# A change to a kernel

A Trainium2 kernel in raw Bass. Each change is traced through the code before it is run; then its result is given, and at the end why.

## The inputs

The reference program's inputs, by name, type and shape:

~~~text
x: float32 [32, 96, 32, 32]
L0_conv_ln1_w: float32 [96]
L0_conv_ln1_b: float32 [96]
L0_conv_ln2_w: float32 [96]
L0_conv_ln2_b: float32 [96]
L0_conv_in_proj_w: float32 [384, 96]
L0_conv_conv_f_w: float32 [192, 1, 4]
L0_conv_conv_f_b: float32 [192]
L0_conv_xproj_f_w: float32 [38, 192]
L0_conv_dtproj_f_w: float32 [192, 6]
L0_conv_dtproj_f_b: float32 [192]
L0_conv_A_f_log: float32 [192, 16]
L0_conv_D_f: float32 [192]
L0_conv_conv_b_w: float32 [192, 1, 4]
L0_conv_conv_b_b: float32 [192]
L0_conv_xproj_b_w: float32 [38, 192]
L0_conv_dtproj_b_w: float32 [192, 6]
L0_conv_dtproj_b_b: float32 [192]
L0_conv_A_b_log: float32 [192, 16]
L0_conv_D_b: float32 [192]
L0_conv_out_proj_w: float32 [96, 192]
L0_conv_dw1_w: float32 [96, 1, 3, 3, 3]
L0_conv_dw1_b: float32 [96]
L0_conv_pw1_w: float32 [384, 96]
L0_conv_pw1_b: float32 [384]
L0_conv_dw2_w: float32 [384, 1, 3, 3, 3]
L0_conv_dw2_b: float32 [384]
L0_conv_pw2_w: float32 [96, 384]
L0_conv_pw2_b: float32 [96]
L1_conv_W_in: float32 [96, 384]
L1_conv_b_in: float32 [384]
L1_conv_w_dw: float32 [192, 1, 3, 3]
L1_conv_b_dw: float32 [192]
L1_conv_A_log: float32 [768, 16]
L1_conv_Dp: float32 [768]
L1_conv_W_x: float32 [768, 38]
L1_conv_W_delta: float32 [6, 768]
L1_conv_b_delta: float32 [768]
L1_conv_ln_g: float32 [192]
L1_conv_ln_b: float32 [192]
L1_conv_W_out: float32 [192, 96]
L2_attn_w1: float32 [192, 96]
L2_attn_bn1_gamma: float32 [192]
L2_attn_bn1_beta: float32 [192]
L2_attn_bn1_mean: float32 [192]
L2_attn_bn1_var: float32 [192]
L2_attn_r: float32 [192, 192]
L2_attn_i: float32 [192, 192]
L2_attn_rb: float32 [192]
L2_attn_ib: float32 [192]
L2_attn_w2: float32 [96, 192]
L2_attn_bn2_gamma: float32 [96]
L2_attn_bn2_beta: float32 [96]
L2_attn_bn2_mean: float32 [96]
L2_attn_bn2_var: float32 [96]
L2_ffn_W1: float32 [384, 96]
L2_ffn_b1: float32 [384]
L2_ffn_W2: float32 [96, 384]
L2_ffn_b2: float32 [96]
L3_attn_w1: float32 [192, 96]
L3_attn_bn1_gamma: float32 [192]
L3_attn_bn1_beta: float32 [192]
L3_attn_bn1_mean: float32 [192]
L3_attn_bn1_var: float32 [192]
L3_attn_r: float32 [192, 192]
L3_attn_i: float32 [192, 192]
L3_attn_rb: float32 [192]
L3_attn_ib: float32 [192]
L3_attn_w2: float32 [96, 192]
L3_attn_bn2_gamma: float32 [96]
L3_attn_bn2_beta: float32 [96]
L3_attn_bn2_mean: float32 [96]
L3_attn_bn2_var: float32 [96]
L3_ffn_W1: float32 [384, 96]
L3_ffn_b1: float32 [384]
L3_ffn_W2: float32 [96, 384]
L3_ffn_b2: float32 [96]
~~~

## The kernel

This version passes the check below. Parts that the changes do not touch are left out, as marked.

~~~python
from contextlib import ExitStack
import math
import numpy as np
import concourse.bass as bass
from concourse import mybir
F32 = mybir.dt.float32
F16 = mybir.dt.float16
BF16 = mybir.dt.bfloat16
F8 = mybir.dt.float8e5
I32 = mybir.dt.int32
ALU = mybir.AluOpType
ACT = mybir.ActivationFunctionType
AX = mybir.AxisListType
IMAGES, C, HW, SIDE = 32, 96, 1024, 32
HALF = 512
FRAMES = 8
SEQS = IMAGES // FRAMES
DI = 192
DLOW, DHIGH = 128, 64
N = 16
# ... lines 21 to 26 left out
def nth(k):
    return k + 1 + LEAD
def one(ap, i):
    return ap[bass.ds(i, 1)].rearrange("a p n -> (a p) n")
class Room:
    def __init__(self, nc, stage, stack):
        self.nc, self.stage, self.stack, self.taken = nc, stage, stack, []
    def sb(self, name, shape, dt=F32):
        return self.stack.enter_context(self.nc.sbuf_tensor(f"{self.stage}_{name}", shape, dt))
    def ps(self, name, shape, dt=F32):
        return self.stack.enter_context(self.nc.psum_tensor(f"{self.stage}_{name}", shape, dt))
    def dma_sem(self, name):
        self.taken.append(self.stack.enter_context(self.nc.semaphore(f"{self.stage}_{name}")))
        return self.taken[-1]
    def step_sems(self, *names):
        dma, made = list(self.taken), [self.dma_sem(name) for name in names]
        with self.nc.Block() as block:
            @block.sync
            def _(sp):
                for s in dma + made:
                    sp.sem_clear(s)
                for s in made:
                    sp.sem_inc(s, LEAD)
        return made
# ... lines 51 to 54 left out
def turns(eng, turn, before, after, unroll=UNROLL, count=IMAGES):
# ... lines 56 to 96 left out
        s_in = [r.dma_sem(f"in{s}") for s in range(SEQS)]
        s_out = [[r.dma_sem(f"out{p}{q}") for q in range(4)] for p in range(2)]
        mean, cent, sqr, var, lnv, rstd, scl, xnd, proj, evac, const, passed = r.step_sems(
            "mean", "cent", "sqr", "var", "lnv", "rstd", "scl", "xnd", "proj", "evac", "const", "passed")
# ... lines 101 to 217 left out
def l0_scan_inputs(nc, back, xmp, w, us, dls, duts, bts, crows, ident):
# ... lines 219 to 221 left out
    BLOCKS = HW // 128
# ... lines 223 to 225 left out
    with ExitStack() as stack:
# ... lines 227 to 234 left out
        bt = r.sb("bt", [128, 2, 2 * BLOCKS * N])
        cw = r.sb("cw", [128, T, 5]); wx = r.sb("wx", [128, T, XD]); wd = r.sb("wd", [128, DI])
        idt = r.sb("id", [128, 128])
        px = r.ps("px", [XD, HW]); pd = r.ps("pd", [128, 2, HW]); pt = r.ps("pt", [128, HW])
        s_w = r.dma_sem("w")
        s_in = [r.dma_sem(f"in{p}") for p in range(2)]
        s_u = [r.dma_sem(f"u{p}") for p in range(UNROLL)]
        s_c = [r.dma_sem(f"c{p}") for p in range(2)]
        s_bt = [r.dma_sem(f"bt{p}") for p in range(2)]
        s_dl = [r.dma_sem(f"dl{p}") for p in range(2)]
        s_du = [r.dma_sem(f"du{p}") for p in range(2)]
        const, taps, conv, silu, xd, dtc, btm, btc, dtm, absd, expd, lnd, sumd, dud, dutm, dutc, passed = r.step_sems(
# ... lines 247 to 253 left out
        with nc.Block() as block:
# ... lines 255 to 304 left out
            def _(dve):
# ... lines 306 to 308 left out
                def turn(k, s):
                    p = s % 2
                    def convolve(j):
# ... lines 312 to 318 left out
                        for t in range(T):
                            if j == 0:
                                ins = dve.tensor_scalar(u[:, v, t, :], tap(t, p, 0), cw[:, t, 0:1], cw[:, t, 4:5],
                                                        ALU.mult, ALU.add)
                            else:
                                dve.wait_ge(taps, nth(11 * (k + 2) + 3 * j + t - 3))
                                ins = dve.scalar_tensor_tensor(out=u[:, v, t, :], in0=tap(t, p, j), scalar=cw[:, t, j:j + 1],
# ... lines 326 to 455 left out
def l0_out_proj(nc, x, ysf, ysb, zs, w, xm, n2):
    with ExitStack() as stack:
        r = Room(nc, "l0out", stack)
        yf, yb, z = (r.sb(n, [128, SEQS, 2, HW]) for n in ("yf", "yb", "z"))
# ... lines 460 to 465 left out
        s_in = [r.dma_sem(f"in{s}") for s in range(SEQS)]
        s_xm = [r.dma_sem(f"xm{s}") for s in range(2)]
        s_n = [r.dma_sem(f"n{s}") for s in range(2)]
        const, zeroed, ysum, gate, proj, resid, mean, cent, sqr, var, lnv, rstd, scl, xnd, passed = r.step_sems(
# ... lines 470 to 589 left out
def banded_conv(nc, stage, tile_of, frame_of, weights, bias, taps_w, steps, per_step, deep, func):
# ... lines 591 to 627 left out
    with ExitStack() as stack:
# ... lines 629 to 647 left out
        zeroed, cleared, turned, mm, evac, back, first, made, added, tapd, merged, done = r.step_sems(
# ... lines 649 to 668 left out
        with nc.Block() as block:
# ... lines 670 to 754 left out
            def _(pe):
                for u in range(UNITS):
                    x = xin[:, u % 2, :, :, :]
                    pe.wait_ge(turned, nth(T * u + T - 1))
                    for n in range(32):
# ... lines 760 to 766 left out
                        sums = pc[:, q // 2 % 4, q % 2, :, :, :]
# ... lines 768 to 884 left out
            def _(dve):
# ... lines 886 to 917 left out
                ins, outs = T, -T
# ... lines 919 to 964 left out
        s_in = [r.dma_sem(f"in{s}") for s in range(2)]
# ... lines 966 to 1005 left out
def l1_in_proj(nc, g2, xm, w, x0, xx, zs):
    TILES = HID // 128
    OUTS = ((0, 128), (128, 128), (256, 128), (384, 64))
    with ExitStack() as stack:
# ... lines 1010 to 1018 left out
        s_in = [r.dma_sem(f"in{s}") for s in range(2)]
        s_x = [r.dma_sem(f"x{s}") for s in range(2)]
        s_out = [r.dma_sem(f"out{q}") for q in range(4)]
        const, back, resid, summed, mean, neg, cent, sqd, var, lnv, rstd, xnd, proj, evac, evacd, passed = r.step_sems(
# ... lines 1023 to 1028 left out
        with nc.Block() as block:
# ... lines 1030 to 1086 left out
            def _(pe):
                pe.wait_ge(s_w, ready)
                def turn(k, s):
# ... lines 1090 to 1106 left out
                    if there(k + 2):
# ... lines 1108 to 1112 left out
                        mm.then_inc(back, 1)
# ... lines 1114 to 1116 left out
                    if there(k + 2):
                        pe.wait_ge(summed, nth(k + 2))
# ... lines 1119 to 1122 left out
            def _(act):
                act.wait_ge(s_w, ready)
                act.wait_ge(const, nth(0))
                def turn(k, s):
                    p, o = s % 2, (s + 1) % 2
                    if there(k + 1):
                        act.wait_ge(cent, nth(k + 1))
                        act.wait_ge(var, nth(k - 1))
                        act.wait_ge(summed, nth(k + 1))
# ... lines 1132 to 1136 left out
                        act.activation(stats[:, o, RSTD:RSTD + 1], stats[:, o, LNV:LNV + 1], ACT.Exp, scale=-0.5).then_inc(rstd, 1)
                    if there(k + 2):
# ... lines 1139 to 1141 left out
                        act.activation(sq[:, p, :], xo[:, p, :], ACT.Copy, accum_out=stats[:, p, SUM:SUM + 1]).then_inc(summed, 1)
# ... lines 1143 to 1149 left out
def l1_scan_inputs(nc, u1, w, dls, duts, bts, crows, ident):
    T, HT = 6, 3
    BLOCKS = HW // 128
    U_OF = (0, 0, 1)
    DU, TURN, OUT = 3, 4, 5
    with ExitStack() as stack:
# ... lines 1156 to 1162 left out
        bt = r.sb("bt", [128, 2, BLOCKS * N])
        wx = r.sb("wx", [128, T, 128]); wsum = r.sb("wsum", [128, 4, 128]); wd = r.sb("wd", [128, T, 128])
        idt = r.sb("id", [128, 128])
        px = r.ps("px", [128, HW]); pd = r.ps("pd", [128, 2, HW]); pt = r.ps("pt", [128, HW])
        s_w = r.dma_sem("w")
        s_in = [r.dma_sem(f"in{s}") for s in range(UNROLL)]
        s_c = [r.dma_sem(f"c{s}") for s in range(2)]
        s_bt = [r.dma_sem(f"bt{s}") for s in range(2)]
        s_dl = [r.dma_sem(f"dl{t}") for t in range(T)]
        s_du = [r.dma_sem(f"du{g}") for g in range(2)]
        const, wsummed, xd, dtc, btm, btc, dtm, plus, absd, expd, lnd, sumd, dud, dutm, dutc, passed = r.step_sems(
# ... lines 1174 to 1177 left out
        def back(k, t, lag):
# ... lines 1179 to 1183 left out
        with nc.Block() as block:
            @block.sync
            def _(sp):
# ... lines 1187 to 1190 left out
                def turn(k, s):
                    for t in range(T):
                        m, v = back(k, t, 3)
                        if there(m):
                            sp.wait_ge(sumd, nth(T * m + v))
                            sp.sem_inc(passed, 1)
                            sp.dma_start(one(dls[:, v], m), dl[:, v, :]).then_inc(s_dl[v], 16)
                        m, v = back(k, t, 6)
                        if v % HT == HT - 1 and there(m):
                            g = v // HT
                            sp.wait_ge(dutc, nth(T * m + v))
                            sp.sem_inc(passed, 1)
                            sp.dma_start(one(duts[:, g], m), dut[:, g, :, :].rearrange("p b c -> p (b c)"))\
                              .then_inc(s_du[g], 16)
                        if t == 3 and there(k + 1):
                            p = (s + 1) % 2
                            sp.wait_ge(dtc, nth(k + 1))
                            sp.sem_inc(passed, 1)
                            sp.dma_start(one(crows, k + 1), dts[N:2 * N, p, :]).then_inc(s_c[p], 16)
                            sp.wait_ge(dud, nth(T * (k - 1) + T - 1))
                            sp.sem_inc(passed, 1)
                            if there(k + 3):
                                load(k + 3, s + 3)
                        if t == 5 and there(k + 1):
                            p = (s + 1) % 2
                            sp.wait_ge(btc, nth(k + 1))
                            sp.sem_inc(passed, 1)
                            sp.dma_start(one(bts, k + 1), bt[:, p, :]).then_inc(s_bt[p], 16)
# ... lines 1219 to 1221 left out
                for s in range(2):
                    sp.wait_ge(s_c[s], 16 * IMAGES // 2)
                    sp.wait_ge(s_bt[s], 16 * IMAGES // 2)
# ... lines 1225 to 1236 left out
            def _(dve):
# ... lines 1238 to 1240 left out
                for g in range(2):
                    dve.tensor_tensor(wsum[:, 2 * g, :], wx[:, HT * g, :], wx[:, HT * g + 1, :], ALU.add).then_inc(wsummed, 1)
                    dve.tensor_copy(wsum[:, 2 * g + 1, :], wx[:, HT * g + 2, :]).then_inc(wsummed, 1)
                def turn(k, s):
                    for t in range(T):
                        if there(k):
# ... lines 1247 to 1252 left out
                            dve.wait_ge(expd, nth(q - 3))
                            dve.scalar_tensor_tensor(out=ab[:, t % 3, :], in0=dl[:, t, :], scalar=-2.0,
                                                     in1=pd[:, t % 2, :], op0=ALU.mult, op1=ALU.add).then_inc(absd, 1)
# ... lines 1256 to 1263 left out
            def _(pe):
# ... lines 1265 to 1267 left out
                def turn(k, s):
# ... lines 1269 to 1292 left out
                    def turn_b():
                        pe.wait_ge(dtc, nth(k + 1))
                        for b in range(BLOCKS):
                            mm = pe.matmul(px[:, b * N:(b + 1) * N], dts[:, p, b * 128:(b + 1) * 128], idt[:, 0:N],
                                           start=True, stop=True)
                        mm.then_inc(btm, 1)
                    for t in range(T):
                        m, v = back(k, t, TURN)
                        if there(m):
                            turn_du(m, v)
                        m, v = back(k, t, -2)
# ... lines 1304 to 1311 left out
            def _(act):
# ... lines 1313 to 1315 left out
                def turn(k, s):
# ... lines 1317 to 1323 left out
                    for t in range(T):
                        m, v = back(k, t, OUT)
                        if there(m):
                            g = v // HT
                            act.wait_ge(dutm, nth(T * m + v))
                            act.wait_ge(s_du[g], m * 16)
                            act.activation(dut[:, g, :, (v % HT) * 128:(v % HT + 1) * 128],
                                           pt[:, :].rearrange("p (b c) -> p b c", b=BLOCKS), ACT.Copy).then_inc(dutc, 1)
                        if there(k):
# ... lines 1333 to 1335 left out
                            act.activation(ln[:, t % 3, :], ab[:, t % 3, :], ACT.Exp).then_inc(expd, 1)
                            act.wait_ge(expd, nth(q))
# ... lines 1338 to 1340 left out
                        if t == 4 and there(k + 1):
                            act.wait_ge(btm, nth(k + 1))
                            act.wait_ge(s_bt[p], (k + 1 - p) * 8)
                            act.activation(bt[:, p, :], px[:, 0:BLOCKS * N], ACT.Copy).then_inc(btc, 1)
                turns(act, turn, 1, 1)
def l1_scans(nc, dls, u1, duts, bts, crows, ys, alog, skip, ident, s_sum):
    T, HT = 6, 3
# ... lines 1348 to 1358 stand in the diff
        u = r.sb("u", [128, 2, HW])
        dut = r.sb("dut", [128, 2, BLOCKS, HT * 128])
        bt = r.sb("bt", [128, 2, BLOCKS, N])
        cc = r.sb("cc", [128, 4, HW])
        dm = r.sb("dm", [128, 2, SCALED, HT * 128])
        da = r.sb("da", [128, 3, HW]); h = [r.sb(f"h{t}", [128, ring, HW]) for t, ring in enumerate(RINGS)]
        pa, pb = (r.sb(n, [128, 2, HW]) for n in ("pa", "pb"))
# ... lines 1366 to 1386 stand in the diff
            body(0, True, False)
            with eng.Fori(1, IMAGES - 1) as b:
                body(b, False, False)
            body(IMAGES - 1, False, True)
        with nc.Block() as block:
            @block.sync
            def _(sp):
                load_all(sp, s_w, consts)
# ... lines 1395 to 1407 stand in the diff
                    sp.dma_start(cc[:, rnd % 4:rnd % 4 + 1, :],
                                 crows[bass.ds(b + rnd // ROUNDS, 1), rnd % N, :].partition_broadcast(128))\
                      .then_inc(s_cc[rnd % 4], 16)
                def store(b):
                    for j, rows, fin in ((1, slice(0, DHIGH), finb), (0, slice(0, DLOW), fina)):
                        sp.wait_ge(fin, nth(b))
                        sp.sem_inc(passed, 1)
                        sp.dma_start(one(ys[:, j, rows], b), yo[rows, j * HW:j * HW + HW]).then_inc(s_y[j], 16)
                def body(b, first, final):
                    for rnd in range(ROUNDS):
                        if not (final and rnd + 3 >= ROUNDS):
                            spread_c(b, rnd + 3)
# ... lines 1420 to 1431 stand in the diff
                images(sp, body)
                store(IMAGES - 1)
                for j in range(2):
                    sp.wait_ge(s_y[j], 16 * IMAGES + 16)
            @block.gpsimd
            def _(pool):
# ... lines 1438 to 1444 stand in the diff
                    pool.tensor_tensor(prods[:, rnd % 2, way], source, cc[:, rnd % 4, :], ALU.mult).then_inc(made, 1)
                def high(b, rnd):
                    pool.wait_ge(scan, nth(b * STEPS + rnd * HT + 2))
# ... lines 1448 to 1454 stand in the diff
                        issue_sum(b, rnd)
                        high(b, rnd)
                        if not (first and rnd == 0):
                            low(*((b, rnd - 1) if rnd else (b - 1, ROUNDS - 1)))
                images(pool, body)
                low(IMAGES - 1, ROUNDS - 1)
            @block.tensor
            def _(pe):
                pe.wait_ge(s_w, ready)
                def turn(b, s):
                    rnd, j = s // HT, s % HT
                    half, n = rnd // N, rnd % N
                    pe.wait_ge(scan, nth(b * STEPS + s - 2))
                    pe.wait_ge(diagd, nth(b * N + (N - 1 if half else n)))
                    for blk in range(SCALED, BLOCKS):
                        pe.matmul(pd[:, s % 2, blk * 128:blk * 128 + 128], dut[:, half, blk, j * 128:j * 128 + 128],
                                  bd[:, n, blk - SCALED, :], start=True, stop=True)
                    for made, blocks in zip((multlo, multhi), HALF_OF):
                        pe.wait_ge(made, nth(b * ROUNDS + rnd))
                        for blk in blocks:
                            mm = pe.transpose(pd[:, s % 2, blk * 128:blk * 128 + 128],
                                              dm[:, rnd % 2, blk, j * 128:j * 128 + 128], idt[:, :])
                    mm.then_inc(trd, 1)
                def add_y(b, rnd, prods, made, target, done, fin):
                    pe.wait_ge(made, nth(b * ROUNDS + rnd))
                    if rnd == 0:
                        pe.wait_ge(fin, nth(b - 1))
                    for blk in range(BLOCKS):
                        mm = pe.matmul(target[:, blk * 128:blk * 128 + 128], prods[:, rnd % 2, blk * 128:blk * 128 + 128], idt[:, :],
                                       start=(rnd == 0 and blk % 4 == 0), stop=(rnd == ROUNDS - 1), is_transpose=True,
                                       skip_group_check=True)
                    mm.then_inc(done, 1)
                def add_b(b, rnd):
# ... lines 1488 to 1493 stand in the diff
                    for blk in range(BLOCKS):
                        for fold in range(2):
                            at = blk * 128 + fold * DHIGH
                            mm = pe.matmul(py[:, 1, blk * 128:blk * 128 + 128], yo[:, HW + at:HW + at + 128], idt[:, :],
                                           start=(blk % 4 == 0 and fold == 0), stop=(fold == 1), is_transpose=True,
                                           skip_group_check=True)
                    mm.then_inc(backb, 1)
                def back_a(b):
                    pe.wait_ge(helda, nth(b))
                    for blk in range(BLOCKS):
                        mm = pe.matmul(py[:, 0, blk * 128:blk * 128 + 128], yo[:, blk * 128:blk * 128 + 128], idt[:, :],
                                       start=(blk % 4 == 0), stop=True, is_transpose=True, skip_group_check=True)
                    mm.then_inc(backa, 1)
                def body(b, first, final):
                    for s in range(STEPS):
                        rnd, j = s // HT, s % HT
                        if not (final and s + 1 == STEPS):
                            turn(b + (s + 1) // STEPS, (s + 1) % STEPS)
                        if not first:
                            if (rnd, j) == (0, 1):
                                add_b(b - 1, ROUNDS - 1)
                            if (rnd, j) == (0, 2):
                                add_a(b - 1, ROUNDS - 2)
                            if (rnd, j) == (1, 2):
                                add_a(b - 1, ROUNDS - 1)
                            if (rnd, j) == (2, 0):
# ... lines 1520 to 1533 stand in the diff
                            add_a(b, rnd - 2)
                turn(0, 0)
                images(pe, body)
                add_b(IMAGES - 1, ROUNDS - 1)
                add_a(IMAGES - 1, ROUNDS - 2)
                add_a(IMAGES - 1, ROUNDS - 1)
# ... lines 1540 to 1542 left out
            def _(dve):
                dve.memset(yo[:, 2 * HW:], 0.0).then_inc(zeroed, 1)
                dve.wait_ge(s_w, ready)
                dve.wait_ge(aexp, nth(0))
                dve.tensor_scalar(a[:, :, :], a[:, :, :], -1.0, None, ALU.mult).then_inc(anegd, 1)
                dve.tensor_tensor(dsum[:, :, :], dd[:, :, 0:1], dd[:, :, 1:2], ALU.add).then_inc(skipd, 1)
                for m in range(2, 4):
# ... lines 1550 to 1563 stand in the diff
                        dve.wait_ge(expd, nth(b * STEPS + s))
# ... lines 1565 to 1583 stand in the diff
                act.activation(a[:, :, :], a[:, :, :], ACT.Exp).then_inc(aexp, 1)
                act.wait_ge(anegd, nth(0))
                def decay(b, s):
                    half, n, j = s // (N * HT), s // HT % N, s % HT
                    act.wait_ge(scan, nth(b * STEPS + s - 3))
                    act.activation(da[:, j, :], dl[:, half, j, :], ACT.Exp, scale=a[:, HT * half + j, n:n + 1])\
                       .then_inc(expd, 1)
                def times_b(b, rnd, blocks):
                    half, n = rnd // N, rnd % N
# ... lines 1593 to 1605 stand in the diff
                                             scale=bt[:, half, blk, n:n + 1])
                        if blk == HALF_OF[0].stop - 1:
# ... lines 1608 to 1633 stand in the diff
        y = r.sb("y", [128, UNROLL, 2, HW])
        z, yc = (r.sb(n, [128, UNROLL, 2, HW]) for n in ("z", "yc"))
        yg, sq = (r.sb(n, [128, 2, 2, HW]) for n in ("yg", "sq"))
        rs = r.sb("rs", [128, 2, HW])
        xin = r.sb("xin", [C, UNROLL, HW]); xo = r.sb("xo", [C, 2, HW])
        avg = r.sb("avg", [128, 128]); lg = r.sb("lg", [128, 2]); lb = r.sb("lb", [128, 2]); eps = r.sb("eps", [128, 1])
        wo = r.sb("wo", [128, 2, C])
# ... lines 1641 to 1644 left out
        const, zeroed, mean, cent, sqr, var, lnv, rstd, scl, gate, proj, resid, passed = r.step_sems(
            "const", "zeroed", "mean", "cent", "sqr", "var", "lnv", "rstd", "scl", "gate", "proj", "resid", "passed")
        consts = [(avg[:, :], w["avg192"]), (lg[:, :], w["ln_g"]), (lb[:, :], w["ln_b"]), (wo[:, 0, :], w["wo"][0:DLOW, :]),
                  (wo[0:DHIGH, 1, :], w["wo"][DLOW:DI, :])]
        ready = 16 * len(consts)
        parts = ((0, slice(0, DLOW)), (1, slice(0, DHIGH)))
        with nc.Block() as block:
            @block.sync
            def _(sp):
                load_all(sp, s_w, consts)
                def load_y(k, v):
                    sp.dma_start(y[:, v, 0, :], one(ys[:, 0], k)).then_inc(s_y[v], 16)
                    sp.dma_start(y[0:DHIGH, v, 1, :], one(ys[:, 1, 0:DHIGH], k)).then_inc(s_y[v], 16)
                def load_z(k, v):
                    sp.dma_start(z[:, v, 0, :], one(zs[:, 0:DLOW, :], k)).then_inc(s_z[v], 16)
                    sp.dma_start(z[0:DHIGH, v, 1, :], one(zs[:, DLOW:DI, :], k)).then_inc(s_z[v], 16)
                def load_x(k, v):
                    sp.dma_start(xin[:, v, :], one(x0, k)).then_inc(s_xin[v], 16)
                def turn(k, s):
                    if there(k + 4):
                        sp.wait_ge(cent, nth(2 * k + 1))
                        sp.sem_inc(passed, 1)
                        load_y(k + 4, s)
                    if there(k + 3):
                        sp.wait_ge(gate, nth(2 * (k - 1) + 1))
                        sp.sem_inc(passed, 1)
                        load_z(k + 3, (s + 3) % UNROLL)
                    if there(k + 1):
                        sp.wait_ge(resid, nth(k - 3))
                        sp.sem_inc(passed, 1)
                        load_x(k + 1, (s + 1) % UNROLL)
                    if there(k - 2):
                        sp.wait_ge(resid, nth(k - 2))
                        sp.sem_inc(passed, 1)
                        sp.dma_start(one(x1, k - 2), xo[:, s % 2, :]).then_inc(s_x[s % 2], 16)
                sp.wait_ge(zeroed, nth(0))
# ... lines 1681 to 1689 left out
            def _(dve):
                dve.memset(y[DHIGH:128, :, 1, :], 0.0).then_inc(zeroed, 1)
                dve.memset(sq[DHIGH:128, :, 1, :], 0.0).then_inc(zeroed, 1)
                dve.memset(yg[DHIGH:128, :, 1, :], 0.0).then_inc(zeroed, 1)
                dve.memset(wo[DHIGH:128, 1, :], 0.0).then_inc(zeroed, 1)
                dve.memset(eps[:, :], 1e-5).then_inc(const, 1)
                dve.wait_ge(s_w, ready)
                def turn(k, s):
# ... lines 1698 to 1704 left out
                    if there(k):
# ... lines 1706 to 1708 left out
                        for q, rows in parts:
                            dve.scalar_tensor_tensor(out=yg[rows, p, q, :], in0=yc[rows, s % UNROLL, q, :],
                                                     scalar=lg[rows, q:q + 1], in1=rs[rows, p, :],
                                                     op0=ALU.mult, op1=ALU.mult).then_inc(scl, 1)
                        for q, rows in parts:
                            dve.wait_ge(scl, nth(2 * k + q))
                            dve.scalar_tensor_tensor(out=yg[rows, p, q, :], in0=yg[rows, p, q, :], scalar=lb[rows, q:q + 1],
                                                     in1=z[rows, s % UNROLL, q, :], op0=ALU.add, op1=ALU.mult).then_inc(gate, 1)
# ... lines 1717 to 1725 left out
            def _(pe):
                pe.wait_ge(s_w, ready)
                pe.wait_ge(zeroed, nth(3))
# ... lines 1729 to 1751 left out
            def _(act):
                act.preload_act_table_set("natural_log_exp_and_others")
                act.wait_ge(const, nth(0))
                def turn(k, s):
# ... lines 1756 to 1761 left out
                    if there(k + 1):
# ... lines 1763 to 1767 left out
                        act.activation(rs[:, o, :], rs[:, o, :], ACT.Exp, scale=-0.5).then_inc(rstd, 1)
                turns(act, turn, 2, 2)
def attention(nc, stage, t_in, w, t_out):
# ... lines 1771 to 1773 left out
    with ExitStack() as stack:
# ... lines 1775 to 1797 left out
        s_in = [r.dma_sem(f"in{s}") for s in range(UNROLL)]
        s_x = [r.dma_sem(f"x{s}") for s in range(2)]
        s_xr = [r.dma_sem(f"xr{s}") for s in range(2)]
        (const, setup, mean, cent, sqr, var, lnv, rstd, xnd, hmm, hev, diff, quad, spin, dft, reads, fold, fixed, gmm, gev, inv,
         bnd, even, odd, whole, resid, passed) = r.step_sems(
# ... lines 1803 to 1811 left out
        def blocks(v):
            return v.rearrange("p (m b n) -> p m b n", m=2, b=2)
        with nc.Block() as block:
            @block.sync
            def _(sp):
# ... lines 1817 to 1819 left out
                def turn(k, s):
                    if there(k + 4):
                        sp.wait_ge(cent, nth(k))
                        sp.sem_inc(passed, 1)
                        load(k + 4, s)
                    p = (s + 1) % 2
                    if there(k - 3):
                        sp.wait_ge(resid, nth(k - 3))
                        sp.sem_inc(passed, 1)
# ... lines 1829 to 1831 left out
                for p in range(2):
                    sp.sem_inc(s_x[p], 16)
# ... lines 1834 to 1839 left out
            def _(act):
# ... lines 1841 to 1845 left out
                act.activation(row[:, 1, :], row[:, 0, :], ACT.Exp, scale=-0.5).then_inc(setup, 1)
                act.activation(col[:, 1:2], col[:, 0:1], ACT.Exp, scale=-0.5).then_inc(setup, 1)
# ... lines 1848 to 1854 left out
                def turn(k, s):
                    for g in range(2):
                        relu(k + 1, s + 1, g)
                    if there(k - 3):
# ... lines 1859 to 1862 left out
                        act.activation(yv[:, QUARTER:HW], pm[:, QUARTER:HW], ACT.Identity, scale=col[:, 2:3]).then_inc(bnd, 1)
# ... lines 1864 to 1875 left out
                    if there(k + 2):
# ... lines 1877 to 1879 left out
                        act.activation(sq[:, s % 2, :], sq[:, s % 2, :], ACT.Exp, scale=-0.5).then_inc(rstd, 1)
# ... lines 1881 to 1958 left out
            def _(dve):
# ... lines 1960 to 1975 left out
                def turn(k, s):
                    q, step = (s + 1) % 2, FOLDS * (k - 1)
                    sums, difs = xs[:, q], xd[:, q]
# ... lines 1979 to 2069 left out
        s_in = [r.dma_sem(f"in{s}") for s in range(UNROLL)]
        s_x = [r.dma_sem(f"x{s}") for s in range(2)]
        s_r = [r.dma_sem(f"r{s}") for s in range(2)]
        (const, mean, cent, sqr, var, lnv, rstd, xnd, mm1, ev1, bias1, cast, castd, mm2, ev2, bias2, resid, passed) = r.step_sems(
            "const", "mean", "cent", "sqr", "var", "lnv", "rstd", "xnd", "mm1", "ev1", "bias1", "cast", "castd", "mm2",
            "ev2", "bias2", "resid", "passed")
# ... lines 2076 to 2223 left out
def l0_scans(nc, stage, dls, us, duts, bts, crows, ys, alog, skip, ident):
    T = 3
    BLOCKS = HW // 128
    ROUNDS = 2 * N
    STEPS = ROUNDS * T
# ... lines 2229 to 2231 left out
    LOADS = 3 * 16
# ... lines 2233 to 2235 left out
    with ExitStack() as stack:
# ... lines 2237 to 2239 left out
        bt = r.sb("bt", [128, 2, 2, BLOCKS, N])
# ... lines 2241 to 2246 left out
        idt = r.sb("id", [128, 128])
        pd = r.ps("pd", [128, 2, HALF]); py = r.ps("py", [128, T, HW])
        s_w = r.dma_sem("w")
        s_in = [r.dma_sem(f"in{s}") for s in range(2)]
        s_cc = [r.dma_sem(f"cc{s}") for s in range(4)]
        s_u, s_y = r.dma_sem("u"), r.dma_sem("y")
        aexp, anegd, cleared, multlo, multhi, multlast, expd, trlo, trhi, scanlo, scanhi, kept, prod, ysum, fin, passed = r.step_sems(
# ... lines 2254 to 2257 left out
        def loaded(eng, c, p):
            eng.wait_ge(s_in[p], c * LOADS + LOADS)
# ... lines 2260 to 2268 left out
        with nc.Block() as block:
            @block.sync
            def _(sp):
# ... lines 2272 to 2277 left out
                def spread_c(c, rnd):
# ... lines 2279 to 2281 left out
                    first, second = (crows[bass.ds(q + v, 1), rnd % N, :] for v in range(2))
# ... lines 2283 to 2342 left out
            def _(pe):
# ... lines 2344 to 2369 left out
                def body(c, first, final):
                    for s in range(STEPS):
                        if not (first and s == 0):
                            turn_hi(c if s else c - 1, (s - 1) % STEPS)
                        summed = (c if s >= 4 else c - 1, (s - 4) % STEPS)
# ... lines 2375 to 2387 left out
            def _(dve):
# ... lines 2389 to 2401 left out
                def scan_hi(c, s):
                    dve.wait_ge(trhi, nth(c * STEPS + s))
                    dve.wait_ge(scanlo, nth(c * STEPS + s))
                    dve.tensor_tensor_scan(h[:, s % 6, HI], da[:, s % 4, HI], pd[:, 1, :], h[:, s % 6, HALF - 1:HALF],
                                           ALU.mult, ALU.add).then_inc(scanhi, 1)
                def finish(c, p, j):
                    dve.wait_ge(ysum, nth(c * STEPS + p * N * T + (N - 1) * T + j))
                    if j == 0:
                        dve.wait_ge(s_u, (2 * c + p) * 16 + 16)
                        dve.wait_ge(s_y, (2 * c + p) * 16)
                    dve.scalar_tensor_tensor(out=yo[:, j, :], in0=u[:, j, :], scalar=dd[:, j:j + 1], in1=py[:, j, :],
                                             op0=ALU.mult, op1=ALU.add).then_inc(fin, 1)
# ... lines 2414 to 2427 left out
            def _(act):
                act.wait_ge(s_w, ready)
                act.activation(a[:, :, :], a[:, :, :], ACT.Exp).then_inc(aexp, 1)
                act.wait_ge(anegd, nth(0))
                def decay(c, s):
                    rnd, j = s // T, s % T
                    act.wait_ge(scanhi, nth(c * STEPS + s - 4))
                    act.activation(da[:, s % 4, :], dl[:, rnd // N, j, :], ACT.Exp, scale=a[:, j, rnd % N:rnd % N + 1])                       .then_inc(expd, 1)
                def multiply(c, rnd, blocks):
                    if blocks.start == 0 and rnd % N == 0:
                        loaded(act, c, rnd // N)
                    for blk in blocks:
# ... lines 2440 to 2443 left out
                        for q in range(2):
                            out, src, b = scaled(c, rnd, blk, q)
                            ins = act.activation(out, src, ACT.Identity, scale=b)
                        if blk == BLOCKS // 2 - 1:
                            ins.then_inc(multlo, 1)
                        if blk == LAST - 1:
                            ins.then_inc(multhi, 1)
# ... lines 2451 to 2474 left out
def build(nc, x, w, out, s_sum):
# ... lines 2476 to 2481 left out
    for back in (False, True):
# ... lines 2483 to 2492 left out
    def volume_conv(name, of, to, steps, per_step):
# ... lines 2494 to 2496 left out
        def tile_of(u, t):
            first, block = t % SEQS * FRAMES + t // SEQS * 4, (per_step + 1) * (u // per_step) + u % per_step
# ... lines 2499 to 2512 left out
    of, to = (t.rearrange("b t p n -> b (t p) n") for t in (xx, u1))
    def tile_of(u, t):
        if u < 3:
            return [(slice(0, 128), of[8 * u + t, 0:DLOW, :], [to[8 * u + t, 0:DLOW, :]])]
        first = 16 * (u - 3) + 2 * t
# ... lines 2518 to 2534 left out
        after = out if layer == 3 else dram("t2", (IMAGES, C, HW))
# ... lines 2536 to 2560 left out
def arranged(v):
# ... lines 2562 to 2587 left out
    def volume_tables(taps, offsets, per_step):
        blocks = taps.reshape(-1, per_step + 1, 32, 27)
        steps = len(blocks)
        cubes = blocks[:, :per_step].reshape(steps * per_step, 32, 3, 3, 3)
        rows = np.zeros((3, steps * per_step, 32, 3, 32, 32), f)
# ... lines 2593 to 2597 left out
        rows = rows.transpose(0, 1, 2, 4, 3, 5).reshape(3, pairs, 2, 32, 3, 32).swapaxes(2, 3)
        band = np.zeros((pairs, 4, 32, 2, 3, 4, 32), f)
        for to in range(4):
# ... lines 2601 to 2608 left out
    for name, per_step in (("dw1", 2), ("dw2", 3)):
        for part, table in volume_tables(v[f"L0_conv_{name}_w"], v[f"L0_conv_{name}_b"], per_step).items():
            w[f"{name}_{part}"] = table
# ... lines 2612 to 2615 left out
    def twice(a):
        return tiles(cat([a, a[DLOW:]]), 2)
    half = cat([np.r_[0:DLOW], np.r_[DI:DI + DLOW], np.r_[DLOW:DI, DI + DLOW:2 * DI]])
    order = cat([half, half + 2 * DI])
    wi, bi = v["L1_conv_W_in"], v["L1_conv_b_in"]
    w["W_in"] = cat([wi[:, :DI], wi[:, DLOW:DI], wi[:, DI:]], 1)
    w["b_in"] = cat([bi[:DI], bi[DLOW:DI], bi[DI:], np.zeros(64, f)]).reshape(4, 128).T
    planes, offsets = v["L1_conv_w_dw"].reshape(DI, 3, 3), v["L1_conv_b_dw"]
    rows = np.zeros((DI, 32, 32, 3), f)
    for x in range(3):
        to = np.arange(max(0, 1 - x), min(32, 33 - x))
        rows[:, to + x - 1, to] = planes[:, None, :, x]
    blocks = np.arange(DI).reshape(6, 32)[[[0, 1, 2, 3], [4, 5, 4, 5]]]
    w["l1dw_band"] = rows[blocks].reshape(2, 4, 8, 4, 32, 32, 3).transpose(0, 2, 1, 4, 3, 5, 6)
    w["l1dw_bias"] = offsets[blocks][[0, 0, 0, 1, 1]].transpose(1, 0, 2).repeat(32, axis=0)
    w["l1dw_taps"] = cat([planes[:DLOW].reshape(DLOW, 1, 9), offsets[:DLOW, None, None]], 2)
# ... lines 2632 to 2636 left out
    w["skip_1"] = np.stack([np.stack([d[0], d[1], d[3], d[4]], 1), np.stack([d[2], d[5], swapped[2], swapped[5]], 1)], 1)
    w["ln_g_1"], w["ln_b_1"] = twice(v["L1_conv_ln_g"]), twice(v["L1_conv_ln_b"])
    w["wo_1"] = v["L1_conv_W_out"]
    for layer in (2, 3):
# ... lines 2641 to 2643 left out
        def norm(p):
            return np.stack([v[a + p + q] for q in ("_gamma", "_beta", "_mean", "_var")])
# ... lines 2646 to 2648 left out
        w[f"cplx_{layer}"] = np.stack([chunks(c) for c in (np.diagonal(v[a + "r"]), np.diagonal(v[a + "i"]),
# ... lines 2650 to 2654 left out
def kernel(**inputs):
    from concourse import bacc
    from concourse.bass_utils import run_bass_kernel_spmd
    v = {name: np.asarray(a) for name, a in inputs.items()}
    arrays = arranged(v) | shape_constants()
    arrays["x"] = v["x"].reshape(IMAGES, C, HW)
    nc = bacc.Bacc("TRN2", target_bir_lowering=False, num_devices=1)
    aps = {}
    for name, a in arrays.items():
# ... lines 2664 to 2670 stand in the diff
~~~

## The check

Each version is built for the chip and then run in the instruction-level simulator with its race detector on. The run must end, and the outputs must be finite and agree with the reference within bounds. A version can fail by a data race, a semaphore race, a deadlock, NaN or inf, wrong values, a read of memory that it has not written, or a refusal by the build. The simulator fills memory that was never written with NaN and refuses most reads of bytes that still belong to an earlier tile.

## Change 1, to the kernel above

~~~diff
--- before.py
+++ after.py
@@ -1348,11 +1348,13 @@
     BLOCKS = HW // 128
     SCALED = 5
     HALF_OF = (range(0, 3), range(3, SCALED))
-    STEP_BLOCKS = ((range(0, 1), range(1, 3), range(3, 5)), (range(0, 2), range(2, 4), range(4, 5)))
+    HALF_BLOCKS = (range(0, BLOCKS // 2), range(BLOCKS // 2, BLOCKS))
+    STEP_BLOCKS = (range(0, 1), range(1, 3), range(3, 5))
     ROUNDS = 2 * N
     STEPS = ROUNDS * HT
-    RINGS = (4, 2, 2)
-    LOADS = (3 * 16, 4 * 16)
+    RINGS = (4, 4, 2)
+    SUMS = 4
+    LOADS = (2 * 16, 3 * 16)
     with ExitStack() as stack:
         r = Room(nc, "l1s", stack)
         dl = r.sb("dl", [128, 2, HT, HW])
@@ -1366,21 +1368,24 @@
         yo = r.sb("yo", [128, 2 * HW + DHIGH])
         a = r.sb("a", [128, T, N]); dd = r.sb("dd", [128, 2, 4]); dsum = r.sb("dsum", [128, 2, 1])
         bd = r.sb("bd", [128, N, BLOCKS - SCALED, 128])
-        idt = r.sb("id", [128, 128])
+        idt = r.sb("id", [128, 128]); dg = r.sb("dg", [128, 2, 128])
         pd = r.ps("pd", [128, 2, HW]); py = r.ps("py", [128, 2, HW])
         s_w = r.dma_sem("w")
         s_in = [r.dma_sem(f"in{s}") for s in range(2)]
+        s_bt = [r.dma_sem(f"bt{s}") for s in range(2)]
         s_cc = [r.dma_sem(f"cc{s}") for s in range(4)]
         s_y = [r.dma_sem(f"y{s}") for s in range(2)]
         r.taken += s_sum
-        aexp, anegd, skipd, multlo, multhi, diagd, expd, trd, scan, begun, prodb, proda, yb, ya, zeroed, heldb, helda, backb, backa, finb, fina, passed = r.step_sems(
-            "aexp", "aneg", "skipd", "multlo", "multhi", "diagd", "expd", "trd", "scan", "begun", "prodb", "proda", "yb", "ya", "zeroed", "heldb", "helda", "backb", "backa", "finb", "fina", "passed")
+        aexp, anegd, skipd, multlo, multhi, diagd, expd, trd, scan, begun, prodb, proda, yb, ya, zeroed, skipped, heldb, helda, backb, backa, finb, fina, passed = r.step_sems(
+            "aexp", "aneg", "skipd", "multlo", "multhi", "diagd", "expd", "trd", "scan", "begun", "prodb", "proda", "yb", "ya", "zeroed", "skipped", "heldb", "helda", "backb", "backa", "finb", "fina", "passed")
         consts = [(a[:, :, :], alog), (dd[:, :, :], skip), (idt[:, :], ident)]
         ready = 16 * len(consts)
+        def diagonal_round(n):
+            return min(2 * n - (N - 1), N - 2)
         def tile(rnd, j):
             return h[j][:, rnd % RINGS[j], :]
         def summed(b, rnd):
-            return b * (ROUNDS // 2 * 16) + rnd // 2 * 16 + 16
+            return b * (ROUNDS // SUMS * 16) + rnd // SUMS * 16 + 16
         def loaded(eng, b, half):
             eng.wait_ge(s_in[half], b * LOADS[half] + LOADS[half])
         def images(eng, body):
@@ -1395,13 +1400,13 @@
                 def load(b, half):
                     sp.dma_start(dut[:, half, :, :], duts[bass.ds(b, 1), half].rearrange("a p n -> p (a n)"))\
                       .then_inc(s_in[half], 16)
-                    sp.dma_start(bt[:, half, :, :], bts[bass.ds(b, 1)].rearrange("a p n -> p (a n)"))\
-                      .then_inc(s_in[half], 16)
                     sp.dma_start(dl[:, half, :, :], dls[bass.ds(b, 1), HT * half:HT * half + HT].rearrange(
                         "a t p n -> p (a t) n")).then_inc(s_in[half], 16)
                     if half == 1:
                         sp.dma_start(u[:, :, :], u1[bass.ds(b, 1)].rearrange("a t p n -> p (a t) n"))\
                           .then_inc(s_in[half], 16)
+                def load_bt(b, half):
+                    sp.dma_start(bt[:, half, :, :], bts[bass.ds(b, 1)].rearrange("a p n -> p (a n)")).then_inc(s_bt[half], 16)
                 def spread_c(b, rnd):
                     sp.wait_ge(proda, nth(b * ROUNDS + rnd - 4))
                     sp.sem_inc(passed, 1)
@@ -1420,12 +1425,18 @@
                         if rnd == 4 and not first:
                             store(b - 1)
                         if rnd == 5 and not first:
+                            load_bt(b, 1)
+                            sp.wait_ge(skipped, nth(b - 1))
+                            sp.sem_inc(passed, 1)
                             load(b, 1)
+                        if rnd == 16 and not final:
+                            load_bt(b + 1, 0)
                         if rnd == 20 and not final:
                             load(b + 1, 0)
                 for j in range(2):
                     sp.sem_inc(s_y[j], 16)
                 for half in range(2):
+                    load_bt(0, half)
                     load(0, half)
                 for rnd in range(3):
                     spread_c(0, rnd)
@@ -1438,7 +1449,7 @@
                 def issue_sum(b, rnd):
                     pool.wait_ge(scan, nth(b * STEPS + rnd * HT + 1))
                     pool.sem_inc(begun, 1)
-                    pool.dma_start(tile(rnd, 0), tile(rnd, 1), accum_op=ALU.add).then_inc(s_sum[rnd % 2], 16)
+                    pool.dma_start(tile(rnd, 0), tile(rnd, 1), accum_op=ALU.add).then_inc(s_sum[rnd % SUMS], 16)
                 def times_c(b, rnd, prods, source, used, made):
                     way = slice(None, None, -1 if rnd >= N else 1)
                     pool.wait_ge(used, nth(b * ROUNDS + rnd - 2))
@@ -1448,7 +1459,7 @@
                     pool.wait_ge(s_cc[rnd % 4], b * (ROUNDS // 4 * 16) + rnd // 4 * 16 + 16)
                     times_c(b, rnd, pb, tile(rnd, 2), yb, prodb)
                 def low(b, rnd):
-                    pool.wait_ge(s_sum[rnd % 2], summed(b, rnd))
+                    pool.wait_ge(s_sum[rnd % SUMS], summed(b, rnd))
                     times_c(b, rnd, pa, tile(rnd, 0), ya, proda)
                 def body(b, first, final):
                     for rnd in range(ROUNDS):
@@ -1488,6 +1499,16 @@
                     add_y(b, rnd, pb, prodb, py[:, 1, :], yb, finb)
                 def add_a(b, rnd):
                     add_y(b, rnd, pa, proda, py[:, 0, :], ya, fina)
+                def add_skip(b, part):
+                    j, blocks = part // 2, HALF_BLOCKS[part % 2]
+                    if part == 0:
+                        pe.wait_ge(skipd, nth(5))
+                        loaded(pe, b, 1)
+                    for blk in blocks:
+                        mm = pe.matmul(py[:, j, blk * 128:blk * 128 + 128], u[:, j, blk * 128:blk * 128 + 128], dg[:, j, :],
+                                       start=False, stop=False, skip_group_check=True)
+                    if part == 3:
+                        mm.then_inc(skipped, 1)
                 def back_b(b):
                     pe.wait_ge(zeroed, nth(0))
                     pe.wait_ge(heldb, nth(b))
@@ -1520,14 +1541,16 @@
                                 back_b(b - 1)
                             if (rnd, j) == (3, 0):
                                 back_a(b - 1)
-                        if (rnd, j) == (2, 1):
+                        if (rnd, j) == (2, 2):
                             add_b(b, 0)
-                        if (rnd, j) == (2, 2):
+                        if (rnd, j) == (3, 0):
                             add_b(b, 1)
-                        if (rnd, j) == (3, 2):
+                        if (rnd, j) == (4, 0):
                             add_a(b, 0)
-                        if (rnd, j) == (4, 0):
+                        if (rnd, j) == (4, 1):
                             add_a(b, 1)
+                        if j == 0 and 24 <= rnd < 28:
+                            add_skip(b, rnd - 24)
                         if rnd > 2 and j == 1:
                             add_b(b, rnd - 1)
                         if rnd > 3 and j == 2:
@@ -1550,14 +1573,9 @@
                     dve.wait_ge(skipd, nth(m - 2))
                     dve.tensor_tensor(dsum[:, :, :], dsum[:, :, :], dd[:, :, m:m + 1], ALU.add).then_inc(skipd, 1)
                 dve.wait_ge(skipd, nth(2))
-                def finish(b, j, rows, back, fin):
-                    dve.wait_ge(back, nth(b))
-                    dve.scalar_tensor_tensor(out=yo[rows, j * HW:j * HW + HW], in0=u[rows, j, :], scalar=dsum[rows, j, 0:1],
-                                             in1=py[rows, j, :], op0=ALU.mult, op1=ALU.add).then_inc(fin, 1)
-                def finish_b(b):
-                    finish(b, 1, slice(0, DHIGH), backb, finb)
-                def finish_a(b):
-                    finish(b, 0, slice(0, DLOW), backa, fina)
+                dve.memset(dg[DHIGH:, 1, :], 0.0).then_inc(skipd, 1)
+                for j, rows in ((0, slice(0, DLOW)), (1, slice(0, DHIGH))):
+                    dve.tensor_scalar(dg[rows, j, :], idt[rows, :], dsum[rows, j, 0:1], None, ALU.mult).then_inc(skipd, 1)
                 def body(b, first, final):
                     for s in range(STEPS):
                         rnd, j = s // HT, s % HT
@@ -1565,19 +1583,13 @@
                         dve.wait_ge(trd, nth(b * STEPS + s))
                         if j == 0:
                             dve.wait_ge(proda, nth(b * ROUNDS + rnd - 4))
-                        if j == 1 and not (first and rnd < 2):
-                            dve.wait_ge(s_sum[rnd % 2], summed(*((b, rnd - 2) if rnd > 1 else (b - 1, rnd + ROUNDS - 2))))
+                        if j == 1 and not (first and rnd < SUMS):
+                            dve.wait_ge(s_sum[rnd % SUMS], summed(*((b, rnd - SUMS) if rnd >= SUMS else (b - 1, rnd + ROUNDS - SUMS))))
                         if j == 2:
                             dve.wait_ge(prodb, nth(b * ROUNDS + rnd - 2))
                         dve.tensor_tensor_scan(tile(rnd, j), da[:, j, :], pd[:, s % 2, :], 0.0, ALU.mult, ALU.add)\
                            .then_inc(scan, 1)
-                        if rnd == 2 and j == 0 and not first:
-                            finish_b(b - 1)
-                        if rnd == 3 and j == 0 and not first:
-                            finish_a(b - 1)
                 images(dve, body)
-                finish_b(IMAGES - 1)
-                finish_a(IMAGES - 1)
             @block.scalar
             def _(act):
                 act.wait_ge(s_w, ready)
@@ -1593,13 +1605,7 @@
                     if blocks.start == 0:
                         if n == 0:
                             loaded(act, b, half)
-                        if half == 0:
-                            if not (isinstance(b, int) and b == 0):
-                                act.wait_ge(trd, nth((b - 1) * STEPS + (N + n) * HT + HT - 1))
-                            for blk in range(SCALED, BLOCKS):
-                                ins = act.activation(bd[:, n, blk - SCALED, :], idt[:, :], ACT.Identity,
-                                                     scale=bt[:, half, blk, n:n + 1])
-                            ins.then_inc(diagd, 1)
+                            act.wait_ge(s_bt[half], b * 16 + 16)
                         act.wait_ge(trd, nth(b * STEPS + (rnd - 1) * HT - 1))
                     for blk in blocks:
                         ins = act.activation(dm[:, rnd % 2, blk, :], dut[:, half, blk, :], ACT.Identity,
@@ -1608,26 +1614,53 @@
                             ins.then_inc(multlo, 1)
                     if blocks.stop == SCALED:
                         ins.then_inc(multhi, 1)
+                def diagonals(b, n):
+                    if not (isinstance(b, int) and b == 0):
+                        act.wait_ge(trd, nth((b - 1) * STEPS + (N + n) * HT + HT - 1))
+                    act.wait_ge(s_bt[0], b * 16 + 16)
+                    for blk in range(SCALED, BLOCKS):
+                        ins = act.activation(bd[:, n, blk - SCALED, :], idt[:, :], ACT.Identity, scale=bt[:, 0, blk, n:n + 1])
+                    ins.then_inc(diagd, 1)
                 def hold(b, j, done, held):
                     act.wait_ge(done, nth(b * ROUNDS + ROUNDS - 1))
                     act.wait_ge(s_y[j], b * 16 + 16)
                     act.activation(yo[:, j * HW:j * HW + HW], py[:, j, :], ACT.Identity).then_inc(held, 1)
+                def finish(b, j, rows, back, fin):
+                    act.wait_ge(back, nth(b))
+                    act.activation(yo[rows, j * HW:j * HW + HW], py[rows, j, :], ACT.Identity).then_inc(fin, 1)
+                def finish_b(b):
+                    finish(b, 1, slice(0, DHIGH), backb, finb)
+                def finish_a(b):
+                    finish(b, 0, slice(0, DLOW), backa, fina)
                 def body(b, first, final):
                     for rnd in range(ROUNDS):
                         ahead = not (final and rnd + 1 == ROUNDS)
                         m, v = b + (rnd + 1) // ROUNDS, (rnd + 1) % ROUNDS
-                        for j, blocks in enumerate(STEP_BLOCKS[v // N]):
+                        for j, blocks in enumerate(STEP_BLOCKS):
                             decay(b, rnd * HT + j)
                             if not first and (rnd, j) == (1, 1):
                                 hold(b - 1, 1, yb, heldb)
+                            if not first and (rnd, j) == (2, 1):
+                                finish_b(b - 1)
                             if not first and (rnd, j) == (2, 2):
                                 hold(b - 1, 0, ya, helda)
+                            if not first and (rnd, j) == (3, 2):
+                                finish_a(b - 1)
                             if ahead:
                                 times_b(m, v, blocks)
+                            if j == 0:
+                                for n in range(N):
+                                    if diagonal_round(n) % ROUNDS == rnd and not (final and diagonal_round(n) < 0):
+                                        diagonals(b if diagonal_round(n) >= 0 else b + 1, n)
+                for n in range(N):
+                    if diagonal_round(n) < 0:
+                        diagonals(0, n)
                 times_b(0, 0, range(0, SCALED))
                 images(act, body)
                 hold(IMAGES - 1, 1, yb, heldb)
                 hold(IMAGES - 1, 0, ya, helda)
+                finish_b(IMAGES - 1)
+                finish_a(IMAGES - 1)
 def l1_out_proj(nc, x0, ys, zs, w, x1):
     with ExitStack() as stack:
         r = Room(nc, "l1out", stack)
@@ -2664,7 +2697,7 @@
         arrays[name] = a = np.ascontiguousarray(a)
         aps[name] = nc.dram_tensor(f"in_{name}", a.shape, mybir.dt.from_np(a.dtype), kind="ExternalInput").ap()
     out = nc.dram_tensor("out", (IMAGES, C, HW), F32, kind="ExternalOutput").ap()
-    with nc.semaphore("sums0") as even, nc.semaphore("sums1") as odd:
-        build(nc, aps.pop("x"), aps, out, [even, odd])
+    with ExitStack() as stack:
+        build(nc, aps.pop("x"), aps, out, [stack.enter_context(nc.semaphore(f"sums{k}")) for k in range(4)])
     r = run_bass_kernel_spmd(nc, [{f"in_{name}": a for name, a in arrays.items()}], core_ids=[0])
     return r.results[0]["out"].reshape(IMAGES, C, SIDE, SIDE)
~~~

### Trace

1. The hunks in order.
 - Constants: `HALF_BLOCKS` new, `STEP_BLOCKS` single, `RINGS` (4,4,2), `SUMS`=4, `LOADS` (32,48).
 - Allocation: `dg` [128,2,128], `s_bt`, `skipped`, `diagonal_round`, `summed` over four semaphores.
 - SP: bt leaves `load`; `load_bt(b,1)` at round 5, `load_bt(b+1,0)` at round 16; `load(b,1)` waits `skipped`.
 - Pool: four sum semaphores.
 - PE: `add_skip` at rounds 24 to 27, `add_b`/`add_a` shifted early.
 - DVE: `finish` gone, `dg` built, sum wait moved to four rounds back.
 - ACT: `diagonals`, `finish_a`, `finish_b`.
 - `kernel`: four sum semaphores.

2. Space. h1 grows by two slots of 1024 fp32, 8192 bytes; `dg` adds 1024 bytes; total 9216 bytes per partition. Listed tiles: dl 2·3·1024·4=24576; u 8192; dut 2·8·384·4=24576; bt 2·8·16·4=1024; cc 16384; dm 2·5·384·4=15360; da 12288; h (4+4+2)·4096=40960; pa, pb 16384; yo (2048+64)·4=8448; a 6·16·4=384; dd 32; dsum 8; bd 16·3·128·4=24576; idt 512; dg 1024. Sum: 24576+8192=32768; 57344; 58368; 74752; 90112; 102400; 143360; 159744; 168192; 168576; 168616; 193192; 193704; 194728. The Trainium skill's SBUF page gives about 208 KiB usable, 212992 bytes. It fits.

3. Sum semaphores. Pool issues round rnd on `s_sum[rnd % 4]`; each semaphore gets 8 increments of 16 per image; `summed(b,rnd)` = b·128 + rnd//4·16 + 16. Round 0: 16; round 31: b·128+7·16+16 = b·128+128. Right. Can two DMAs on one semaphore be in flight? Round 4's DMA follows `scan` of (4,1), which waits for sum of round 0 before writing. So each semaphore has one in flight. For image b, rounds 0 to 3 wait `summed(b-1, rnd+28)` = (b-1)·128+7·16+16, right. `r.taken += s_sum` clears all four.

4. h rings. h1 slot rnd%4 is written at (rnd,1) after sum rnd-4 ended; the DMA reads tile(rnd,1). h0 slot rnd%4 is written at (rnd,0) after `proda` of rnd-4, which followed the sum. Does `high` use h[2] with ring 2: wait `prodb` rnd-2. Fine. Does the scan take an initial 0.0: yes, so no previous state is needed. With `first` and rnd<4, no wait and no earlier user. Good.

5. bt timing. `load_bt(b,1)` at round 5 of image b overwrites bt half 1, last read by `times_b(b-1, 16..31)`. The last, v=31, is issued on ACT in round 30 of b-1. What wait precedes it on SP? `store(b-1)` at round 4 waits `finb` and `fina` of b-1. finb, fina are now incremented on ACT in order, after times_b of b-1; ScalarE is strict FIFO and `finish` comes after hold and PE's round trip. Closed. For `load_bt(b+1,0)` at round 16: bt half 0 is read by `times_b(b,0..15)` and `diagonals(b,n)`. The reads of `times_b(b,15)` are issued in ACT round 14. diagonals(b,n) run in `diagonal_round(n)` = min(2n-15, 14): n=15 gives 14, n=14 gives 13, n=8 gives 1, n=7 gives -1, that is round 31 of the previous image, n=0 gives -15, round 17. So the last bt half 0 read is ACT round 14. SP in round 16 first calls `spread_c(b,19)`, which waits `proda` of round 15: low(b,15) needs scan (15,0) and expd of (15,·), and expd of (15,0) comes after ACT round 14. In ACT round 14, j=0 runs the diagonals, before decay (15,0). Closed; same with times_b(b,15) in round 14.

6. Who waits for new bt? `diagonals(b+1,0)` in round 17 of image b waits `s_bt[0]` ≥ (b+1)·16+16; loaded at SP round 16. `times_b` at n==0 waits `s_bt[half]` ≥ b·16+16. Image 0: `load_bt(0,half)` gives 16. Half 1 of image b, loaded at SP round 5 of b, b·16+16 in total. Good. Deadlock question: ACT round 17 blocks on load_bt(b+1,0), which needs proda of 15. That needs Pool and ACT rounds up to 15. Closed.

7. bd reuse. `diagonals(b+1,n)` overwrites bd[n], read by PE turn of rounds n and N+n of image b. ACT waits `trd` of b·96+(16+n)·3+2. For n=0 at ACT round 17, j=0, after decay (17,0) and times_b(18): it waits turn (16,2). PE turn needs mults of round 16, made already. n=7 at round 31: turn (23,2). n=8 at round 1 of b+1: turn (24,2) of b. n=15 at round 14: (31,2). No cycle. `diagd` values: PE waits b·16+n, order of increments per image must be n ascending: n=0..7 in rounds 17,19,...,31; n=8.. in rounds 1,3,...,11 (n=13), 13 (n=14), 14 (n=15). Ascending. Is n due on time? PE turn (n,0) needs diagonals(b,n): n=8 made in round 1; n=15 in round 14. Second half needs b·16+15, fine. Initial: diagonals(0,n) for n 0 to 7 before `images`. In the first image diagonal_round(n)≥0 calls are `diagonals(b,n)` with b=0 integer, no trd wait. In final, negative ones are skipped. In the loop, `diagonals(b+1,n)` with b symbolic waits `trd` of b. For body(0) with b+1=1, integer 1: waits trd (0)·96. Good. Python `diagonal_round(n) % 32`: -15%32=17. Good.

8. u and `skipped`. `add_skip` matmul: out py[:, j, blk], lhsT u[:, j, block], rhs dg[:, j]: out = u_blockᵀ·diag, a transposed scaled u, added to the accumulator, which the transposed products also fill. For j=0, py is [position, channel], same layout as `add_y` with `is_transpose=True`. Later hold copies it and back_a transposes: skip becomes d·u in natural layout. For j=1 the folds: yo[:, HW+at: +128], fold 1 shifted by 64 columns adds rows 64 to 127. With dg[64:,1]=0 and u rows 64 to 127 of tile 1 holding duplicates, the upper columns receive 0. Then sum gives d·u in the first 64 rows. Old dsum rows 0 to 63 were applied once. Right.

9. Accumulation. Do `add_y` transposes add in fp32? Products are fp32; the passing code accumulates so. `add_skip` has start=False after add_a(b,0), which has start at blk%4==0; bits of both banks are set by then. At rnd 24, add_b(b,23) was issued in (24,1) and others earlier. py[:,0] started by add_a(b,0) at (4,0). The stop=True at round 31 comes later. Good. Was u read before NaN-free? u is loaded in full by `u1`. `dg[DHIGH:,1]` memset, rows 0 to 63 filled, dg[:,0] full. `skipd`: 1 add, 2 adds, memset, 2 scalings: six, `nth(5)` covers all. The start partition 64 is shared by output only; idt rows and dsum rows start at 0.

10. u reload. SP waits `skipped` nth(b-1) before load(b,1); `load` also overwrites dl and dut half 1. Their readers, decay, `times_b` and PE turns of b-1, end before `finb`. `skipped` is one per image. PE waits `loaded(pe,b,1)`: s_in[1] ≥ b·48+48, three DMAs. Half 0: two, 32. `load(b+1,0)` at round 20 waits via proda of 19; PE dut[0] reads stop at round 15. Closed.

11. PE early adds. Old add_b(b,0) at (2,1) and add_b(b,1) at (2,2); new (2,2) and (3,0). add_b(b,2) is at (3,1). add_a(b,0) (4,0), add_a(b,1) (4,1), add_a(b,2) at (4,2). Order holds. add_b(b,0) waits `finb` nth(b-1), now from ACT `finish_b` at (2,1). ACT reaches it after decay (2,1), needing scan of step 4. finish_b waits `backb` from PE back_b at (2,0), whose turn is step 7: it needs multlo/multhi of round 2 and scan step 5. Scan 5 needs expd 5, decay(1,2), before. Mults of round 2 come in ACT round 1. PE back_b waits heldb from ACT (1,1). Closed. finish_a at ACT (3,2): backa from PE (3,0), after turn step 10, round 3 mults from ACT round 2, and scan step 8. PE before back_a: add_b(b,0) at (2,2) needs finb and prodb of 0. add_b(b,1) at (3,0) needs prodb 1, which needs scan (1,2). PE turn at (2,2) is step 9, mults of 3: times_b(3) done in ACT round 2. ACT (2,2) hold(a) waits `ya` of b-1 from PE (1,2), turn step 6, round 2 mults ready. It precedes blocks 3 and 4 of times_b(3); no loop. add_a(b,0) at (4,0) has turn step 13 (round 4), ACT round 3: blocks 3 and 4 of times_b(4) follow finish_a in (3,2); PE reaches back_a at (3,0) with step 10 only. Closed. Pool prodb of round 2 waits `yb` 0, issued at (2,2); scan 2 steps stay ahead only to round 3: scan (3,2) waits prodb 1, fine. Scan (4,0) waits proda 0, needing ya of -2 rounds, b-1's round 30, at PE (0,2). proda 2 needs ya 0 at PE (4,0); scan (6,0) needs proda 2. PE (4,0) issues turn 13, waiting scan step 11. Closed. PE order in (3,0): does add_b(b,1) precede or follow back_a? Different py halves; either is fine.

12. yo and PSUM banks. finish_b reads py[:,1] after backb, before add_b starts, which waits finb. It writes yo rows 0 to 63 of HW.. while hold(a) writes yo[:, 0:HW]: same engine, disjoint. back_b's reads of yo are done by backb, although the last fold reads HW+at+64 to 2·HW+64, zeroed. Hold(b) of the next image waits `s_y`. The finish_a write overwrites yo after backa. ACT finishing in image tail waits backs issued by PE after its loop, in left-out lines.

13. Forecast. The riskiest access is the reload of u, dl and dut half 1 against the PE skip matmuls; `sp.wait_ge(skipped, nth(b - 1))` orders it, with `store` before it. The next is ACT's in-order stall on `backa`, closed in step 11. No fault was found; a pass is expected.

Verdict before the run: it passes the check (chance of passing: 77 in 100).

### Result

The version read memory that it had not written, or went out of bounds.

~~~text
RuntimeError: Attempt to read data for sbuf tensor l1s_dut (id: 150) accessed memory that's potentially conflicting with
  - l1p_dts (line 35, 
~~~

## Trying a fix

The message, cut after `line 35,`, says that `l1s_dut` was read while its bytes could still belong to `l1p_dts`, a tile named for another stage. PE's `turn(0, 0)` multiplies `dut[:, half, blk, ...]` for blocks 5 to 7 before it waits for `multlo` and `multhi`; its wait on `scan` asks for nothing yet. Formerly `diagd` followed `loaded(act, b, half)`. Now `diagonals(0, n)` runs before `times_b(0, 0, ...)` and waits only on `s_bt[0]`, so `diagd` says nothing about `dut`. A repair can put `s_in[0]` reaching 32 before PE's first read. Waiting on PE does this at the reader and leaves the early diagonals alone. Later image starts and every half 1 need nothing: ACT waits for the load before `decay` of (31,1) or (15,1), whose scan PE awaits.

~~~diff
--- before.py
+++ after.py
@@ -1556,4 +1556,5 @@
                         if rnd > 3 and j == 2:
                             add_a(b, rnd - 2)
+                loaded(pe, 0, 0)
                 turn(0, 0)
                 images(pe, body)
~~~

`loaded(pe, 0, 0)` waits for 32 on `s_in[0]`, the two loads of image 0, which SP issues without needing PE. The next increments belong to `load(b + 1, 0)` in round 20, after PE's work on earlier rounds, so no semaphore race or cycle is added. No space changes. The remaining risk is a fault hidden so far, in the skip accumulation or the ACT finishes; recounting both found none. Chance of passing: 85 in 100.

The patched version passed the check.

The run confirms that the message is gone with one added wait and that no second fault shows in the simulator; the patched version was not run on a chip. It cures the fault and keeps the change. It gives up only a possible overlap of PE's first matmuls with the load of `dl`, which `s_in[0]` also counts. `loaded(act, 0, 0)` before the first `diagonals` would serve too, but would hold those diagonals back.

## Why change 1 failed

A wait covers only the instruction that makes the counted increment and whatever that increment is ordered after. That comes from the code; the Trainium skill's DMA page adds that data has landed only at the full count. Before the change, ACT's `loaded` stood above the removed `diagd` block in `times_b`, and that protected PE's first matmuls. On a chip the read would be exposed as well, since nothing orders the load before the matmul (not run).

The trace in hindsight. No step asked who orders PE's own read of `dut`. Step 6 inquired who waits for the new `bt` and stopped there. Step 7 noted "Initial: diagonals(0,n) for n 0 to 7 before `images`" and checked the order, count and timeliness of `diagd`, but not what the semaphore had covered besides `bd`.

Running `turn(0, 0)` by hand, wait by wait, would have exposed it.

Step 10 treated `dut` only as a buffer being overwritten, not as one first read. Step 13 therefore ranked the wrong access as riskiest. The byte total in step 2 and the `diagd` order in step 7 recount correctly.

Two slips did not decide the run. Step 1 says that the adds moved early, but the diff moves the first two `add_b` and the first two `add_a` to later steps, as step 11 lists. Step 6 says that `load_bt(b + 1, 0)` needs Pool and ACT only up to round 15. Pool calls `low(b, 15)` in its round 16, after `high(b, 16)`, which waits for the scan of (16,2) and so for ACT's decay of (16,2). ACT issues that before round 17, so there is still no cycle.

To carry over. When the producer of a semaphore moves ahead of a load wait, list every buffer that its waiters read under that semaphore's cover, and trace the first trip, where the lagged waits are met at once.
